# First hand-synchronised Bass version of the pre-LN sink-window attention block plus int8 linear, with split-fp16 matmuls and deferred per-engine instruction queues

A Trainium2 kernel in raw Bass, reviewed for correctness before it was run.

## The reference

~~~python
import numpy as np
import jax
import jax.numpy as jnp
def _softmax(x, axis=-1):
    return jax.nn.softmax(x, axis=axis)
def _gelu(x):
    return jax.nn.gelu(x, approximate=True)
def _silu(x):
    return jax.nn.silu(x)
def _sigmoid(x):
    return jax.nn.sigmoid(x)
def _layernorm(x, axis=-1, eps=1e-05):
    m = jnp.mean(x, axis=axis, keepdims=True)
    v = jnp.var(x, axis=axis, keepdims=True)
    return (x - m) / jnp.sqrt(v + eps)
def _scatter_add(tgt, idx, src, axis=0):
    return tgt.at[idx].add(src)
def _segment_sum(src, seg, n):
    return jax.ops.segment_sum(src, seg, n)
kernel_name = 'mk_seq_preln_d1_jaxref_r8_a25073'
def setup_inputs(seed: int=0):
    np.random.seed(seed)
    _w = jnp.asarray
    def _L0_attn_setup():
        import jax, jax.numpy as jnp
        import numpy as np
        N_HEADS = 16
        N_KV_HEADS = 4
        HEAD_DIM = 128
        D_MODEL = 256
        SINK = 4
        WINDOW = 32
        B, T = (2, 256)
        def _sink_window_mask(t: int) -> jnp.ndarray:
            pos = jnp.arange(t)
            q = pos[:, None]
            k = pos[None, :]
            return (k <= q) & ((k < SINK) | (k >= q - WINDOW + 1))
        def _masked_softmax(scores: jnp.ndarray, mask: jnp.ndarray) -> jnp.ndarray:
            floor = jnp.finfo(scores.dtype).min
            ms = jnp.where(mask, scores, floor)
            row_max = jnp.max(ms, axis=-1, keepdims=True)
            row_max = jnp.where(jnp.isfinite(row_max), row_max, jnp.zeros_like(row_max))
            ex = jnp.exp(ms - row_max) * mask.astype(scores.dtype)
            denom = jnp.maximum(jnp.sum(ex, axis=-1, keepdims=True), 1e-09)
            return ex / denom
        key = jax.random.key(seed)
        k0, k1, k2, k3, k4 = jax.random.split(key, 5)
        s = 1.0 / np.sqrt(D_MODEL)
        return {'x': jax.random.normal(k0, (B, T, D_MODEL), dtype=jnp.float32), 'wq': jax.random.normal(k1, (N_HEADS * HEAD_DIM, D_MODEL), dtype=jnp.float32) * s, 'wk': jax.random.normal(k2, (N_KV_HEADS * HEAD_DIM, D_MODEL), dtype=jnp.float32) * s, 'wv': jax.random.normal(k3, (N_KV_HEADS * HEAD_DIM, D_MODEL), dtype=jnp.float32) * s, 'wo': jax.random.normal(k4, (D_MODEL, N_HEADS * HEAD_DIM), dtype=jnp.float32) * s}
    _L0_attn_in = _L0_attn_setup()
    def _L0_ffn_setup():
        import jax, jax.numpy as jnp
        import numpy as np
        QMAX = 127.0
        QMIN = -128.0
        key = jax.random.key(seed)
        k1, k2, k3 = jax.random.split(key, 3)
        B, N, D, O = (4, 512, 256, 256)
        x = jax.random.normal(k1, (B, N, D), dtype=jnp.float32)
        weight = jax.random.normal(k2, (O, D), dtype=jnp.float32)
        bias = jax.random.normal(k3, (O,), dtype=jnp.float32)
        return {'x': x, 'weight': weight, 'bias': bias}
    _L0_ffn_in = _L0_ffn_setup()
    _d = {'L0_attn_x': _L0_attn_in['x'], 'L0_attn_wq': _L0_attn_in['wq'], 'L0_attn_wk': _L0_attn_in['wk'], 'L0_attn_wv': _L0_attn_in['wv'], 'L0_attn_wo': _L0_attn_in['wo'], 'L0_ffn_weight': _L0_ffn_in['weight'], 'L0_ffn_bias': _L0_ffn_in['bias']}
    _x0 = _d['L0_attn_x']
    _d['L0_attn_x'] = jax.random.normal(jax.random.fold_in(jax.random.key(seed), 1), (16, 256, 256), dtype=_x0.dtype)
    del _x0
    return _d
def reference(L0_attn_x, L0_attn_wq, L0_attn_wk, L0_attn_wv, L0_attn_wo, L0_ffn_weight, L0_ffn_bias):
    def _L0_attn_ref(x, wq, wk, wv, wo):
        import jax, jax.numpy as jnp
        import numpy as np
        N_HEADS = 16
        N_KV_HEADS = 4
        HEAD_DIM = 128
        D_MODEL = 256
        SINK = 4
        WINDOW = 32
        B, T = (2, 256)
        def _sink_window_mask(t: int) -> jnp.ndarray:
            pos = jnp.arange(t)
            q = pos[:, None]
            k = pos[None, :]
            return (k <= q) & ((k < SINK) | (k >= q - WINDOW + 1))
        def _masked_softmax(scores: jnp.ndarray, mask: jnp.ndarray) -> jnp.ndarray:
            floor = jnp.finfo(scores.dtype).min
            ms = jnp.where(mask, scores, floor)
            row_max = jnp.max(ms, axis=-1, keepdims=True)
            row_max = jnp.where(jnp.isfinite(row_max), row_max, jnp.zeros_like(row_max))
            ex = jnp.exp(ms - row_max) * mask.astype(scores.dtype)
            denom = jnp.maximum(jnp.sum(ex, axis=-1, keepdims=True), 1e-09)
            return ex / denom
        b, t, _ = x.shape
        group = N_HEADS // N_KV_HEADS
        q = (x @ wq.T).reshape(b, t, N_HEADS, HEAD_DIM).transpose(0, 2, 1, 3)
        k = (x @ wk.T).reshape(b, t, N_KV_HEADS, HEAD_DIM).transpose(0, 2, 1, 3)
        v = (x @ wv.T).reshape(b, t, N_KV_HEADS, HEAD_DIM).transpose(0, 2, 1, 3)
        k_full = jnp.repeat(k, group, axis=1)
        v_full = jnp.repeat(v, group, axis=1)
        scores = jnp.einsum('bhtd,bhsd->bhts', q, k_full) / np.sqrt(HEAD_DIM)
        mask = _sink_window_mask(t)[None, None, :, :]
        attn = _masked_softmax(scores.astype(jnp.float32), mask).astype(x.dtype)
        out = jnp.einsum('bhts,bhsd->bhtd', attn, v_full)
        out = out.transpose(0, 2, 1, 3).reshape(b, t, N_HEADS * HEAD_DIM)
        return out @ wo.T
    def _L0_ffn_ref(x, weight, bias):
        import jax, jax.numpy as jnp
        import numpy as np
        QMAX = 127.0
        QMIN = -128.0
        w_max = jnp.clip(jnp.max(jnp.abs(weight), axis=1, keepdims=True), 1e-08, None)
        w_scale = w_max / QMAX
        w_q = jnp.clip(jnp.round(weight / w_scale), QMIN, QMAX).astype(jnp.int8)
        w_scale = w_scale.squeeze(1).astype(jnp.float32)
        x_max = jnp.max(jnp.abs(x), axis=2, keepdims=True)
        x_scale = jnp.maximum(x_max / QMAX, 1e-12)
        x_q = jnp.clip(jnp.round(x / x_scale), QMIN, QMAX).astype(jnp.int8)
        acc = jnp.einsum('bnd,od->bno', x_q.astype(jnp.int32), w_q.astype(jnp.int32))
        y = acc.astype(jnp.float32) * x_scale.astype(jnp.float32) * w_scale[None, None, :]
        y = y + bias
        return y.astype(x.dtype)
    x = L0_attn_x
    x = x + _L0_attn_ref(_layernorm(x, axis=-1), L0_attn_wq, L0_attn_wk, L0_attn_wv, L0_attn_wo)
    x = x + _L0_ffn_ref(_layernorm(x, axis=-1), L0_ffn_weight, L0_ffn_bias)
    return x
_drawn_inputs = setup_inputs
def setup_inputs(seed=0):
    import zlib
    import numpy as np
    out = dict(_drawn_inputs(seed))
    spreads = {}
    factors = {}
    for name, (base, spread) in spreads.items():
        noise = np.random.default_rng([zlib.crc32(name.encode()), seed]).standard_normal(out[name].shape)
        drawn = base * np.exp(spread * noise) if base else spread * noise
        out[name] = jnp.asarray(drawn.astype(out[name].dtype))
    for name, factor in factors.items():
        out[name] = (out[name] * factor).astype(out[name].dtype)
    return out
~~~

## The kernel

A first version; none has passed the check yet.

The kernel runs layernorm, grouped-query attention with four sink keys and a 32-key window, the output projection, a second layernorm and an int8-style linear for 16 batches on one core. Near-fp32 accuracy comes from splitting each operand into fp16 high and low parts and issuing three products. Attention works on nine overlapping 32-query blocks against 64 gathered keys, so four heads fill 128 partitions. A `Streams` helper records closures per engine with semaphore events and replays them in one `Block`, software-pipelined over 64 (batch, group) units.

~~~python
from contextlib import ExitStack
import concourse.bass as bass
from concourse import mybir
F32 = mybir.dt.float32
F16 = mybir.dt.float16
BF16 = mybir.dt.bfloat16
I32 = mybir.dt.int32
ALU = mybir.AluOpType
ACT = mybir.ActivationFunctionType
AX = mybir.AxisListType
B, T, D = 16, 256, 256
H, KV, HD = 16, 4, 128
NT = 9
STEP, WIN, KEYS = 28, 32, 64
P_UP = 32768.0
MAGIC = 12582912.0
NU = B * KV
GROUPS = [(0, 3), (3, 6), (6, 9)]
class Streams:
    def __init__(self, nc, ctx):
        self.nc, self.ctx = nc, ctx
        self.queue = {e: [] for e in ("pe", "act", "dve", "pool", "sp")}
        self.sems, self.count, self.seen = {}, {}, {}
    def sem(self, name):
        if name not in self.sems:
            self.sems[name] = self.ctx.enter_context(self.nc.semaphore(name))
            self.count[name] = 0
        return self.sems[name]
    def wait(self, eng, events):
        for name, value in events:
            if self.seen.get((eng, name), 0) < value:
                self.seen[(eng, name)] = value
                s = self.sem(name)
                self.queue[eng].append(lambda e, s=s, v=value: e.wait_ge(s, v))
    def put(self, eng, make, after=(), sig=None, inc=1):
        self.wait(eng, after)
        if sig is None:
            self.queue[eng].append(make)
            return None
        s = self.sem(sig)
        self.count[sig] += inc
        self.queue[eng].append(lambda e: make(e).then_inc(s, inc))
        return (sig, self.count[sig])
    def run(self, eng, e):
        for f in self.queue[eng]:
            f(e)
def build(nc, x_d, wq_d, wk_d, wv_d, wo_d, wf_d, bias_d, mask_d, idh_d, idb_d, idf_d, out_d):
    with ExitStack() as ctx:
        def sb(name, shape, dt):
            return ctx.enter_context(nc.sbuf_tensor(name, shape, dt))
        S = Streams(nc, ctx)
        put = S.put
        X = sb("X", [128, 2 * B, D], F32)
        WqT = sb("WqT", [128, 2, 2, H * HD], F16)
        WkT = sb("WkT", [128, 2, 2, KV * HD], F16)
        WvT = sb("WvT", [128, 2, 2, KV * HD], F16)
        WoT = sb("WoT", [128, H, 2, D], F16)
        WfT = sb("WfT", [128, 2, D], BF16)
        wsrow = sb("wsrow", [128, D], F32)
        brow = sb("brow", [128, D], F32)
        mask = sb("mask", [128, NT, KEYS], F32)
        idh = sb("idh", [128, 128], F16)
        idb = sb("idb", [128, 128], BF16)
        idf = sb("idf", [128, 128], F32)
        big = sb("big", [128, 4096], F32)
        pool16 = sb("pool16", [128, 8192], F16)
        bighl = pool16[:, :].rearrange("p (l n) -> p l n", l=2)
        small = sb("small", [128, 2, 1024], F32)
        smallhl = sb("smallhl", [128, 2, 2, 1024], F16)
        wf = sb("wf", [128, 2, D], F32)
        wfr = sb("wfr", [128, 2, D], F32)
        wfi = sb("wfi", [128, 2, D], BF16)
        ones = sb("ones", [128, 128], F32)
        diag = sb("diag", [128, 2, 128], F32)
        am = sb("am", [128, 4], F32)
        amx = sb("amx", [128, 4], F32)
        up = sb("up", [128, 4], F32)
        dn = sb("dn", [128, 4], F32)
        esc = sb("esc", [128, 1], F32)
        nsc = sb("nsc", [128, 1], F32)
        osc = sb("osc", [128, 1], F32)
        ft = sb("ft", [128, 8], F32)
        cst = sb("cst", [128, 4], F32)
        st = sb("st", [128, 2, 2, 6], F32)
        mv = sb("mv", [128, 2, 2, 2], F32)
        rs = sb("rs", [128, 2, 2, 2], F32)
        xn = sb("xn", [128, 2, D], F32)
        xhl = sb("xhl", [128, 2, 2, D], F16)
        xT = sb("xT", [128, 2, 2, 2, T], F16)
        Qs = sb("Qs", [128, 2, 2, NT * 128], F16)
        Kw = sb("Kw", [128, 2, KV, 2, 8, KEYS], F16)
        Vn = sb("Vn", [128, 2, 2, 512], F16)
        VW0 = sb("VW0", [128, 8, 2, 512], F16)
        VW = [VW0[:, :, :, :], big[:, :].bitcast(F16).rearrange("p (w l n) -> p w l n", w=8, l=2)]
        Sm = sb("Sm", [128, NT, KEYS], F32)
        mx = sb("mx", [128, 2, NT], F32)
        nb = sb("nb", [128, 2, NT], F32)
        sm = sb("sm", [128, 2, NT], F32)
        sg = sb("sg", [128, 2, NT], F32)
        rr = sb("rr", [128, 2, NT], F32)
        E = sb("E", [128, 2, NT, KEYS], F32)
        Pn = small[:, :, 0:NT * KEYS].rearrange("p u (s k) -> p u s k", k=KEYS)
        PP = sb("PP", [128, 2, NT, 2, KEYS], F16)
        PT = sb("PT", [128, 2, 1024], F16)
        OT = pool16[:, 0:4096].rearrange("p (u l h t) -> p u l h t", u=2, l=2, h=4)
        st2 = sb("st2", [128, 2, 6], F32)
        mv2 = sb("mv2", [128, 2, 2], F32)
        rs2 = sb("rs2", [128, 2, 2], F32)
        fx = sb("fx", [128, 8], F32)
        xn2 = pool16[:, 7168:8192].bitcast(F32).rearrange("p (t d) -> p t d", t=2)
        xr = sb("xr", [128, 2, D], F32)
        xq = sb("xq", [128, 2, D], BF16)
        xqT = sb("xqT", [128, 2, T], BF16)
        y = pool16[:, 6144:7168].bitcast(F32).rearrange("p (t d) -> p t d", t=2)
        yo = pool16[:, 4096:6144].bitcast(F32).rearrange("p (u t d) -> p u t d", u=2, t=2)
        banks = [ctx.enter_context(nc.psum_tensor(f"ps{i}", [128, 512], F32)) for i in range(8)]
        free = {i: [] for i in range(8)}
        PROJ, SBANK, PTB, OBANK, OUTB = [0, 1], [2, 3], 4, [5, 6], 7
        turn = {"proj": 0, "o": 0, "w": 0}
        def next_bank(kind, pool):
            i = pool[turn[kind] % len(pool)]
            turn[kind] += 1
            return i
        def half(i, dt):
            return banks[i][:, :].bitcast(dt)
        def load(dst, src, name):
            return put("sp", lambda e: e.dma_start(dst, src), sig=name, inc=16)
        ld_idh = load(idh[:, :], idh_d, "ld_idh")
        ld_x = [None] * B
        x_v = x_d.rearrange("b (t p) d -> b p t d", p=128)
        out_v = out_d.rearrange("b (t p) d -> b p t d", p=128)
        def load_x(b):
            ld_x[b] = load(X[:, 2 * b:2 * b + 2, :], x_v[b], f"ld_x{b}")
        load_x(0)
        ld_k = load(small[:, 0, :].rearrange("p (t d) -> p t d", d=D), wk_d.rearrange("(t p) d -> p t d", p=128), "ld_k")
        ld_v = load(small[:, 1, :].rearrange("p (t d) -> p t d", d=D), wv_d.rearrange("(t p) d -> p t d", p=128), "ld_v")
        ld_q = load(big[:, :].rearrange("p (t d) -> p t d", d=D), wq_d.rearrange("(t p) d -> p t d", p=128), "ld_q")
        ld_mask = load(mask[:, :, :], mask_d, "ld_mask")
        ld_idb = load(idb[:, :], idb_d, "ld_idb")
        ld_idf = load(idf[:, :], idf_d, "ld_idf")
        ld_wf = load(wf[:, :, :], wf_d.rearrange("(t p) d -> p t d", p=128), "ld_wf")
        ld_b = load(brow[:, :], bass.AP(bias_d.tensor, bias_d.offset, [[0, 128], [1, D]]), "ld_b")
        for b in range(1, B):
            load_x(b)
        c_ev = put("dve", lambda e: e.memset(cst[:, 0:2], 1e-5), sig="cst")
        c_ev = put("dve", lambda e: e.memset(cst[:, 2:4], -0.5), sig="cst")
        ones_ev = put("dve", lambda e: e.memset(ones[:, :], 1.0), sig="cst")
        xt_ready, k_ready, vw_ready = {}, {}, {}
        last_xhl, xt_readers, kw_free, vn_free, vw_free = [], {0: [], 1: []}, {0: [], 1: []}, [], {0: [], 1: []}
        def rstd(dst, tmp, var, after, name):
            a = put("pool", lambda e: e.tensor_tensor(tmp, var, cst[:, 0:2], ALU.add), after=after + [c_ev], sig=name)
            return put("pool", lambda e: e.tensor_tensor(dst, tmp, cst[:, 2:4], ALU.pow), after=[a], sig=name)
        def ln_stats(b):
            p = b % 2
            for t in range(2):
                a = put("dve", lambda e, t=t: e.bn_stats(st[:, p, t, :], X[:, 2 * b + t, :]), after=[ld_x[b]], sig="ln_st")
                a = put("dve", lambda e, t=t: e.bn_aggr(mv[:, p, t, :], st[:, p, t, :]), after=[a], sig="ln_st")
            return rstd(rs[:, p, :, 0], rs[:, p, :, 1], mv[:, p, :, 1], [a], "ln_rs")
        def ln_norm(b, ev):
            nonlocal last_xhl
            p = b % 2
            for t in range(2):
                a = put("dve", lambda e, t=t: e.tensor_scalar(xn[:, t, :], X[:, 2 * b + t, :], mv[:, p, t, 0:1],
                                                              rs[:, p, t, 0:1], ALU.subtract, ALU.mult),
                        after=[ev] + xn_free, sig="ln_xn")
            h = put("act", lambda e: e.activation(xhl[:, :, 0, :], xn[:, :, :], ACT.Copy), after=[a] + last_xhl, sig="ln_h")
            lo = put("pool", lambda e: e.tensor_tensor(xhl[:, :, 1, :], xn[:, :, :], xhl[:, :, 0, :], ALU.subtract),
                     after=[h] + last_xhl, sig="ln_l")
            xn_free[:] = [lo]
            return [h, lo]
        xn_free = []
        def x_transpose(b, ev):
            nonlocal last_xhl
            i = next_bank("proj", PROJ)
            v = half(i, F16).rearrange("p (k l t) -> p k l t", k=2, l=2)
            S.wait("pe", ev + free[i] + [ld_idh])
            for k in range(2):
                for l in range(2):
                    for t in range(2):
                        last = k == 1 and l == 1 and t == 1
                        a = put("pe", lambda e, k=k, l=l, t=t: e.transpose(v[:, k, l, t * 128:t * 128 + 128],
                                                                           xhl[:, t, l, k * 128:k * 128 + 128], idh[:, :]),
                                sig="xt_ps" if last else None)
            last_xhl = [a]
            c = put("dve", lambda e: e.tensor_copy(xT[:, b % 2].rearrange("p k l t -> p (k l t)"), half(i, F16)),
                    after=[a] + xt_readers[b % 2], sig="xt")
            free[i] = [c]
            xt_ready[b] = c
        PAIRS = [(0, 0), (0, 1), (1, 0)]
        def k_proj(b):
            evs = []
            for f in range(2):
                i = next_bank("proj", PROJ)
                S.wait("pe", [xt_ready[b]] + w_ready["k"] + free[i])
                for j in range(2):
                    g = 2 * f + j
                    n = 0
                    for k in range(2):
                        for wl, xl in PAIRS:
                            n += 1
                            a = put("pe", lambda e, g=g, j=j, k=k, wl=wl, xl=xl, n=n: e.matmul(
                                banks[i][:, j * 256:j * 256 + 256], WkT[:, k, wl, g * 128:g * 128 + 128],
                                xT[:, b % 2, k, xl, :], start=(n == 1), stop=(n == 6)),
                                sig="k_ps" if (j == 1 and n == 6) else None)
                src = bass.AP(banks[i], 0, [[512, 128], [256, 2], [STEP, 8], [1, KEYS - 4]])
                snk = bass.AP(banks[i], 0, [[512, 128], [256, 2], [0, 8], [1, 4]])
                dst = [Kw[:, b % 2, 2 * f:2 * f + 2, l] for l in range(2)]
                put("act", lambda e, s=src, d=dst: e.activation(d[0][:, :, :, 4:KEYS], s, ACT.Copy),
                    after=[a] + kw_free[b % 2])
                h = put("act", lambda e, s=snk, d=dst: e.activation(d[0][:, :, :, 0:4], s, ACT.Copy), sig="k_h")
                put("dve", lambda e, s=src, d=dst: e.tensor_tensor(d[1][:, :, :, 4:KEYS], s, d[0][:, :, :, 4:KEYS],
                                                                   ALU.subtract), after=[h] + kw_free[b % 2])
                lo = put("dve", lambda e, s=snk, d=dst: e.tensor_tensor(d[1][:, :, :, 0:4], s, d[0][:, :, :, 0:4],
                                                                        ALU.subtract), sig="k_l")
                free[i] = [lo]
                evs.append(lo)
            k_ready[b] = [evs[-1]]
        def v_proj(b):
            nonlocal vn_free
            evs = []
            for t in range(2):
                i = next_bank("proj", PROJ)
                S.wait("pe", [xt_ready[b]] + w_ready["v"] + free[i])
                n = 0
                for k in range(2):
                    for xl, wl in PAIRS:
                        n += 1
                        a = put("pe", lambda e, t=t, k=k, wl=wl, xl=xl, n=n: e.matmul(
                            banks[i][:, :], xT[:, b % 2, k, xl, t * 128:t * 128 + 128], WvT[:, k, wl, :],
                            start=(n == 1), stop=(n == 6)), sig="v_ps" if n == 6 else None)
                h = put("act", lambda e, i=i, t=t: e.activation(Vn[:, t, 0, :], banks[i][:, :], ACT.Copy),
                        after=[a] + vn_free, sig="v_h")
                lo = put("dve", lambda e, i=i, t=t: e.tensor_tensor(Vn[:, t, 1, :], banks[i][:, :], Vn[:, t, 0, :],
                                                                    ALU.subtract), after=[h] + vn_free, sig="v_l")
                free[i] = [lo]
                evs.append(lo)
            p = b % 2
            S.wait("sp", [evs[-1]] + vw_free[p])
            name = f"vw{p}"
            def dma(dst, src):
                return put("sp", lambda e: e.dma_start(dst, src), sig=name, inc=16)
            pitch = 2 * 2 * 512
            for w in range(8):
                dma(VW[p][0:4, w, :, :], Vn[0:4, 0, :, :])
                dma(VW[p][64:68, w, 0, :], Vn[0:4, 0, 0, :])
            for w in range(8):
                k0 = STEP * w
                while k0 < STEP * w + 60:
                    k1 = min(STEP * w + 60, (k0 // 128 + 1) * 128)
                    r = 4 + k0 - STEP * w
                    t, q = k0 // 128, k0 % 128
                    n = k1 - k0
                    dma(VW[p][r:r + n, w, :, :], Vn[q:q + n, t, :, :])
                    a = dma(VW[p][64 + r:64 + r + n, w, 0, :], Vn[q:q + n, t, 0, :])
                    k0 = k1
            vn_free = [a]
            vw_ready[b] = a
        q_ready, qs_free, q_last = {}, {0: [], 1: []}, {}
        def q_fill(u, f):
            b, g = divmod(u, KV)
            p = u % 2
            i = next_bank("proj", PROJ)
            S.wait("pe", [xt_ready[b]] + w_ready["q"][:] + free[i])
            for j in range(2):
                h = 4 * g + 2 * f + j
                n = 0
                for k in range(2):
                    for wl, xl in PAIRS:
                        n += 1
                        a = put("pe", lambda e, h=h, j=j, k=k, wl=wl, xl=xl, n=n: e.matmul(
                            banks[i][:, j * 256:j * 256 + 256], WqT[:, k, wl, h * 128:h * 128 + 128],
                            xT[:, b % 2, k, xl, :], start=(n == 1), stop=(n == 6)),
                            sig="q_ps" if (j == 1 and n == 6) else None)
            if g == KV - 1 and f == 1:
                xt_readers[b % 2] = [a]
            src = bass.AP(banks[i], 0, [[512, 128], [256, 2], [STEP, NT], [1, 32]])
            dst = [bass.AP(Qs, ((p * 2 + l) * NT * 128) + 64 * f, [[4 * NT * 128, 128], [32, 2], [128, NT], [1, 32]])
                   for l in range(2)]
            hi = put("act", lambda e: e.activation(dst[0], src, ACT.Copy), after=[a] + qs_free[p], sig="q_h")
            lo = put("dve", lambda e: e.tensor_tensor(dst[1], src, dst[0], ALU.subtract), after=[hi] + qs_free[p], sig="q_l")
            free[i] = [lo]
            q_ready[u] = lo
        s_evs = {}
        sm_free, e_free, pn_free, pp_free = [], {0: [], 1: []}, {0: [], 1: []}, {0: [], 1: []}
        def scores(u):
            b, g = divmod(u, KV)
            p = u % 2
            for c, (s0, s1) in enumerate([(0, 5), (5, 9)]):
                i = SBANK[c]
                S.wait("pe", [q_ready[u]] + k_ready[b] + free[i])
                for s in range(s0, s1):
                    w = max(s - 1, 0)
                    for n, (ql, kl) in enumerate(PAIRS):
                        a = put("pe", lambda e, s=s, s0=s0, w=w, n=n, ql=ql, kl=kl, i=i: e.matmul(
                            banks[i][:, (s - s0) * KEYS:(s - s0 + 1) * KEYS], Qs[:, p, ql, s * 128:s * 128 + 128],
                            Kw[:, b % 2, g, kl, w, :], start=(n == 0), stop=(n == 2)),
                            sig="s_ps" if (s == s1 - 1 and n == 2) else None)
                m = put("dve", lambda e, i=i, s0=s0, s1=s1: e.tensor_tensor(
                    Sm[:, s0:s1, :], banks[i][:, 0:(s1 - s0) * KEYS].rearrange("p (s k) -> p s k", k=KEYS),
                    mask[:, s0:s1, :], ALU.add), after=[a, ld_mask] + sm_free, sig="s_m")
                free[i] = [m]
            qs_free[p] = [a]
            if g == KV - 1:
                kw_free[b % 2] = [a]
            r = put("dve", lambda e: e.tensor_reduce(mx[:, p, :], Sm[:, :, :], AX.X, ALU.max), after=[m], sig="s_mx")
            s_evs[u] = put("dve", lambda e: e.tensor_scalar(nb[:, p, :], mx[:, p, :], nsc[:, 0:1], -3.0e38, ALU.mult, ALU.max),
                           after=[r, scale_ev], sig="s_nb")
        def exps(u, s0, s1):
            nonlocal sm_free
            p = u % 2
            for s in range(s0, s1):
                a = put("act", lambda e, s=s: e.activation(E[:, p, s, :], Sm[:, s, :], ACT.Exp, bias=nb[:, p, s:s + 1],
                                                           scale=esc[:, 0:1], accum_out=sm[:, p, s:s + 1]),
                        after=[s_evs[u]] + e_free[p], sig="exp" if s == s1 - 1 else None)
            sm_free = [a]
            return a
        pp_ready = {}
        def probs(u, ev):
            p = u % 2
            a = put("dve", lambda e: e.tensor_scalar(sg[:, p, :], sm[:, p, :], 1e-9, 1.0 / P_UP, ALU.max, ALU.mult),
                    after=[ev], sig="p_r")
            a = put("dve", lambda e: e.reciprocal(rr[:, p, :], sg[:, p, :]), after=[a], sig="p_r")
            n = put("pool", lambda e: e.tensor_tensor(Pn[:, p], E[:, p],
                                                      rr[:, p, :].unsqueeze(2).to_broadcast([128, NT, KEYS]), ALU.mult),
                    after=[a] + pn_free[p], sig="p_n")
            e_free[p] = [n]
            h = put("act", lambda e: e.activation(PP[:, p, :, 0, :], Pn[:, p], ACT.Copy), after=[n] + pp_free[p], sig="p_h")
            lo = put("pool", lambda e: e.tensor_tensor(PP[:, p, :, 1, :], Pn[:, p], PP[:, p, :, 0, :], ALU.subtract),
                     after=[h] + pp_free[p], sig="p_l")
            pn_free[p] = [lo]
            pp_ready[u] = lo
        OFF = [0] + [128 + 112 * s for s in range(NT)]
        pt_ready, pt_free = {}, {0: [], 1: []}
        def p_transpose(u):
            p = u % 2
            v = half(PTB, F16)
            S.wait("pe", [pp_ready[u]] + free[PTB])
            for s in range(NT):
                mv_ap = idh[:, :] if s == 0 else idh[:, :].rearrange("p (h q) -> p h q", q=32)[:, :, 4:32]
                a = put("pe", lambda e, s=s, m=mv_ap: e.transpose(v[:, OFF[s]:OFF[s + 1]], PP[:, p, s].rearrange("p l k -> p (l k)"), m),
                        sig="pt_ps" if s == NT - 1 else None)
            pp_free[p] = [a]
            c = put("dve", lambda e: e.tensor_copy(PT[:, p, :], v), after=[a] + pt_free[p], sig="pt")
            free[PTB] = [c]
            pt_ready[u] = c
        o_ready, ot_free = {}, {0: [], 1: []}
        def pv(u, gi):
            b, g = divmod(u, KV)
            p = u % 2
            s0, s1 = GROUPS[gi]
            i = next_bank("o", OBANK)
            W = 28 * (s1 - s0) + (4 if gi == 0 else 0)
            q0 = 0 if gi == 0 else STEP * s0 + 4
            S.wait("pe", [pt_ready[u], vw_ready[b]] + free[i])
            for s in range(s0, s1):
                w = max(s - 1, 0)
                n = 32 if s == 0 else 28
                at = (0 if s == 0 else STEP * s + 4) - q0
                o = banks[i][:, 0:4 * W].rearrange("p (h q) -> p h q", q=W)[:, :, at:at + n]
                put("pe", lambda e, s=s, w=w, o=o: e.matmul(o, VW[b % 2][:, w, 0, g * 128:g * 128 + 128],
                                                            PT[:, p, OFF[s]:OFF[s + 1]], start=True, stop=False))
                a = put("pe", lambda e, s=s, w=w, o=o: e.matmul(o, VW[b % 2][0:64, w, 1, g * 128:g * 128 + 128],
                                                                PT[0:64, p, OFF[s]:OFF[s + 1]], start=False, stop=True),
                        sig="o_ps" if s == s1 - 1 else None)
            if gi == 2:
                pt_free[p] = [a]
                if g == KV - 1:
                    vw_free[b % 2] = [a]
            src = banks[i][:, 0:4 * W].rearrange("p (h q) -> p h q", q=W)
            hi = put("act", lambda e: e.activation(OT[:, p, 0, :, q0:q0 + W], src, ACT.Copy, scale=1.0 / P_UP),
                     after=[a] + ot_free[p], sig="o_h")
            lo = put("dve", lambda e: e.scalar_tensor_tensor(OT[:, p, 1, :, q0:q0 + W], src, 1.0 / P_UP,
                                                             OT[:, p, 0, :, q0:q0 + W], ALU.mult, ALU.subtract),
                     after=[hi] + ot_free[p], sig="o_l")
            free[i] = [lo]
            o_ready[u] = lo
        out_done = {}
        def out_proj(u):
            b, g = divmod(u, KV)
            p = u % 2
            S.wait("pe", [o_ready[u]] + w_ready["o"] + (free[OUTB] if g == 0 else []))
            first = g == 0
            for h in range(4):
                for t in range(2):
                    for ol, wl in PAIRS:
                        last = h == 3 and t == 1 and (ol, wl) == PAIRS[-1]
                        a = put("pe", lambda e, h=h, t=t, ol=ol, wl=wl, first=first, last=last: e.matmul(
                            banks[OUTB][:, t * 256:t * 256 + 256], OT[:, p, ol, h, t * 128:t * 128 + 128],
                            WoT[:, 4 * g + h, wl, :], start=first, stop=(last and g == KV - 1), skip_group_check=True),
                            sig="out_ps" if last else None)
                        first = False
            ot_free[p] = [a]
            out_done[u] = a
        ffn = {}
        def ffn_quant(b):
            x2 = X[:, 2 * b:2 * b + 2, :]
            a = put("dve", lambda e: e.scalar_tensor_tensor(x2, banks[OUTB][:, :].rearrange("p (t d) -> p t d", t=2), osc[:, 0:1],
                                                            x2, ALU.mult, ALU.add),
                    after=[out_done[KV * b + 3], oscale_ev], sig="f_x2")
            free[OUTB] = [a]
            for t in range(2):
                c = put("dve", lambda e, t=t: e.bn_stats(st2[:, t, :], X[:, 2 * b + t, :]), after=[a], sig="f_st")
                c = put("dve", lambda e, t=t: e.bn_aggr(mv2[:, t, :], st2[:, t, :]), after=[c], sig="f_st")
            r = rstd(rs2[:, :, 0], rs2[:, :, 1], mv2[:, :, 1], [c], "f_rs")
            return r
        def ffn_quant2(b, r):
            for t in range(2):
                c = put("dve", lambda e, t=t: e.tensor_scalar(xn2[:, t, :], X[:, 2 * b + t, :], mv2[:, t, 0:1],
                                                              rs2[:, t, 0:1], ALU.subtract, ALU.mult), after=[r] + ffn["xn2_free"], sig="f_xn")
            c = put("dve", lambda e: e.tensor_reduce(fx[:, 0:2], xn2[:, :, :], AX.X, ALU.max, apply_absolute_value=True),
                    after=[c], sig="f_s")
            c = put("dve", lambda e: e.tensor_scalar(fx[:, 2:4], fx[:, 0:2], 1.0 / 127.0, 1e-12, ALU.mult, ALU.max),
                    after=[c], sig="f_s")
            xs = put("dve", lambda e: e.reciprocal(fx[:, 4:6], fx[:, 2:4]), after=[c], sig="f_s")
            for t in range(2):
                c = put("dve", lambda e, t=t: e.tensor_scalar(xr[:, t, :], xn2[:, t, :], fx[:, 4 + t:5 + t], MAGIC,
                                                              ALU.mult, ALU.add), after=[xs], sig="f_xr")
            c = put("dve", lambda e: e.tensor_scalar(xq[:, :, :], xr[:, :, :], MAGIC, 127.0, ALU.subtract, ALU.min),
                    after=[c] + ffn.get("xq_free", []), sig="f_xq")
            return c
        def ffn_t(b, ev):
            i = next_bank("proj", PROJ)
            v = half(i, BF16)[:, 0:512].rearrange("p (k t) -> p k t", k=2)
            S.wait("pe", [ev, ld_idb] + free[i])
            for k in range(2):
                for t in range(2):
                    a = put("pe", lambda e, k=k, t=t: e.transpose(v[:, k, t * 128:t * 128 + 128],
                                                                  xq[:, t, k * 128:k * 128 + 128], idb[:, :]),
                            sig="f_tps" if (k == 1 and t == 1) else None)
            ffn["xq_free"] = [a]
            c = put("dve", lambda e: e.tensor_copy(xqT[:, :, :], v), after=[a] + ffn.get("xqT_free", []), sig="f_t")
            free[i] = [c]
            return c
        def ffn_mm(b, ev):
            i = next_bank("proj", PROJ)
            S.wait("pe", [ev] + w_ready["f"] + free[i])
            for t in range(2):
                for k in range(2):
                    a = put("pe", lambda e, t=t, k=k: e.matmul(banks[i][:, t * 256:t * 256 + 256], xqT[:, k, t * 128:t * 128 + 128],
                                                               WfT[:, k, :], start=(k == 0), stop=(k == 1)),
                            sig="f_ps" if (t == 1 and k == 1) else None)
            ffn["xqT_free"] = [a]
            for t in range(2):
                c = put("dve", lambda e, t=t: e.scalar_tensor_tensor(y[:, t, :], banks[i][:, t * 256:t * 256 + 256],
                                                                     fx[:, 2 + t:3 + t], wsrow[:, :], ALU.mult, ALU.mult),
                        after=[a, wsrow_ev] + ffn.get("y_free", []), sig="f_y")
            free[i] = [c]
            p = b % 2
            z = put("pool", lambda e: e.tensor_tensor(yo[:, p], y[:, :, :], brow[:, :].unsqueeze(1).to_broadcast([128, 2, D]),
                                                      ALU.add), after=[c, ld_b] + ffn.get(("yo_free", p), []), sig="f_o")
            ffn["y_free"] = [z]
            z = put("pool", lambda e: e.tensor_tensor(yo[:, p], yo[:, p], X[:, 2 * b:2 * b + 2, :], ALU.add), after=[z], sig="f_o")
            o = put("sp", lambda e: e.dma_start(out_v[b], yo[:, p]), after=[z], sig=f"out{p}", inc=16)
            ffn[("yo_free", p)] = [o]
        w_ready = {}
        scale_ev = oscale_ev = wsrow_ev = None
        def scale_of(c, src, ev):
            a = put("dve", lambda e: e.tensor_reduce(am[:, c:c + 1], src, AX.X, ALU.max, apply_absolute_value=True), after=[ev], sig="w_s")
            a = put("pool", lambda e: e.partition_all_reduce(amx[:, c:c + 1], am[:, c:c + 1], 128, bass.bass_isa.ReduceOp.max),
                    after=[a], sig="w_ar")
            a = put("dve", lambda e: e.tensor_scalar(amx[:, c:c + 1], amx[:, c:c + 1], 1e-30, 1e30, ALU.max, ALU.min), after=[a], sig="w_s")
            a = put("dve", lambda e: e.tensor_scalar(dn[:, c:c + 1].bitcast(I32), amx[:, c:c + 1].bitcast(I32), 0x7F800000, None,
                                                     ALU.bitwise_and), after=[a], sig="w_s")
            a = put("dve", lambda e: e.tensor_scalar(dn[:, c:c + 1], dn[:, c:c + 1], 1.0 / 64.0, None, ALU.mult), after=[a], sig="w_s")
            return put("dve", lambda e: e.reciprocal(up[:, c:c + 1], dn[:, c:c + 1]), after=[a], sig="w_s")
        def split(hi, lo, src, c, after):
            h = put("act", lambda e: e.activation(hi, src, ACT.Copy, scale=up[:, c:c + 1]), after=after, sig="w_h")
            return put("dve", lambda e: e.scalar_tensor_tensor(lo, src, up[:, c:c + 1], hi, ALU.mult, ALU.subtract), after=[h] + after, sig="w_l")
        WP = [0, 1, 2, 3, 4]
        flip = [0]
        def w_bank(parts, dst, after, name):
            i = next_bank("w", WP)
            v = half(i, F16)
            S.wait("pe", after + free[i] + [ld_idh])
            for n, src in enumerate(parts):
                a = put("pe", lambda e, n=n, src=src: e.transpose(v[:, n * 128:n * 128 + 128], src, idh[:, :]),
                        sig="w_ps" if n == len(parts) - 1 else None)
            flip[0] += 1
            shaped = v if len(dst.shape) == 2 else v.rearrange("p (k l t) -> p k l t", k=2, l=2)
            if flip[0] % 2:
                c = put("act", lambda e: e.copy(dst, shaped), after=[a], sig="w_ta_" + name)
            else:
                c = put("dve", lambda e: e.tensor_copy(dst, shaped), after=[a], sig="w_td_" + name)
            free[i] = [c]
            return a, c
        def rows_t(hl, wt, n, ev, name):
            got = {}
            for j in range(n // 2):
                parts = [hl[:, l, (2 * j + t) * D + k * 128:(2 * j + t) * D + k * 128 + 128]
                         for k in range(2) for l in range(2) for t in range(2)]
                a, c = w_bank(parts, wt[:, :, :, 256 * j:256 * j + 256], ev, name)
                got[c[0]] = c
            return a, list(got.values())
        c0 = ln_stats(0)
        lnev = ln_norm(0, c0)
        se = scale_of(1, small[:, 0, :], ld_k)
        kl_ev = split(smallhl[:, 0, 0, :], smallhl[:, 0, 1, :], small[:, 0, :], 1, [se])
        se = scale_of(2, small[:, 1, :], ld_v)
        vl_ev = split(smallhl[:, 1, 0, :], smallhl[:, 1, 1, :], small[:, 1, :], 2, [se])
        x_transpose(0, lnev)
        _, w_ready["k"] = rows_t(smallhl[:, 0], WkT, 4, [kl_ev], "k")
        _, w_ready["v"] = rows_t(smallhl[:, 1], WvT, 4, [vl_ev], "v")
        v_proj(0)
        k_proj(0)
        sq = scale_of(0, big[:, :], ld_q)
        a = put("dve", lambda e: e.tensor_tensor(ft[:, 0:1], dn[:, 0:1], dn[:, 1:2], ALU.mult), after=[sq], sig="w_s")
        a = put("dve", lambda e: e.tensor_scalar(esc[:, :], ft[:, 0:1], 1.0 / (HD ** 0.5), None, ALU.mult), after=[a], sig="w_s")
        scale_ev = put("dve", lambda e: e.tensor_scalar(nsc[:, :], esc[:, :], -1.0, None, ALU.mult), after=[a], sig="w_s")
        ql_ev = split(bighl[:, 0, :], bighl[:, 1, :], big[:, :], 0, [sq])
        last_t, w_ready["q"] = rows_t(bighl, WqT, 16, [ql_ev], "q")
        ld_o = put("sp", lambda e: e.dma_start(big[:, :].rearrange("p (t d) -> p t d", t=2), wo_d.rearrange("(t p) d -> p t d", p=128)),
                   after=[ql_ev], sig="ld_o", inc=16)
        so = scale_of(3, big[:, :], ld_o)
        oscale_ev = put("dve", lambda e: e.tensor_tensor(osc[:, :], dn[:, 2:3], dn[:, 3:4], ALU.mult), after=[so], sig="w_s")
        ol_ev = split(bighl[:, 0, :], bighl[:, 1, :], big[:, :], 3, [so, last_t])
        got = {}
        for j in range(H // 2):
            parts = [bighl[:, l, t * 2048 + h * 128:t * 2048 + h * 128 + 128]
                     for h in (2 * j, 2 * j + 1) for l in range(2) for t in range(2)]
            wo_t, c = w_bank(parts, WoT[:, 2 * j:2 * j + 2].rearrange("p h l o -> p (h l o)"), [ol_ev], "o")
            got[c[0]] = c
        w_ready["o"] = list(got.values())
        vw_free[1] = [ol_ev]
        pn_free[0] = pn_free[1] = [vl_ev]
        ot_free[0] = ot_free[1] = [wo_t]
        ffn["y_free"] = ffn["xn2_free"] = [wo_t]
        ffn[("yo_free", 0)] = ffn[("yo_free", 1)] = [wo_t]
        a = put("dve", lambda e: e.tensor_reduce(ft[:, 2:4], wf[:, :, :], AX.X, ALU.max, apply_absolute_value=True), after=[ld_wf], sig="wf")
        a = put("dve", lambda e: e.tensor_scalar(ft[:, 2:4], ft[:, 2:4], 1e-8, None, ALU.max), after=[a], sig="wf")
        a = put("dve", lambda e: e.tensor_scalar(ft[:, 4:6], ft[:, 2:4], 1.0 / 127.0, None, ALU.mult), after=[a], sig="wf")
        a = put("dve", lambda e: e.scalar_tensor_tensor(ft[:, 6:8], ft[:, 4:6], -128.0, ft[:, 2:4], ALU.mult, ALU.add), after=[a], sig="wf")
        a = put("dve", lambda e: e.tensor_tensor(ft[:, 6:8], ft[:, 6:8], ft[:, 4:6], ALU.add), after=[a], sig="wf")
        a = put("dve", lambda e: e.scalar_tensor_tensor(ft[:, 4:6], ft[:, 6:8], 1.0 / 127.0, ft[:, 4:6], ALU.mult, ALU.add), after=[a], sig="wf")
        ws = a
        a = put("dve", lambda e: e.reciprocal(ft[:, 6:8], ft[:, 4:6]), after=[a], sig="wf")
        for t in range(2):
            c = put("dve", lambda e, t=t: e.tensor_scalar(wfr[:, t, :], wf[:, t, :], ft[:, 6 + t:7 + t], MAGIC, ALU.mult, ALU.add),
                    after=[a], sig="wf")
        wi = put("dve", lambda e: e.tensor_scalar(wfi[:, :, :], wfr[:, :, :], MAGIC, 127.0, ALU.subtract, ALU.min), after=[c], sig="wf")
        for t in range(2):
            dg = put("dve", lambda e, t=t: e.tensor_scalar(diag[:, t, :], idf[:, :], ft[:, 4 + t:5 + t], None, ALU.mult),
                     after=[ws, ld_idf], sig="wf")
        i = next_bank("w", WP)
        v = half(i, BF16)[:, 0:512].rearrange("p (k o) -> p k o", k=2)
        S.wait("pe", [wi, ld_idb] + free[i])
        for k in range(2):
            for t in range(2):
                a = put("pe", lambda e, k=k, t=t: e.transpose(v[:, k, t * 128:t * 128 + 128], wfi[:, t, k * 128:k * 128 + 128], idb[:, :]),
                        sig="wf_ps" if (k == 1 and t == 1) else None)
        c = put("dve", lambda e: e.tensor_copy(WfT[:, :, :], v), after=[a], sig="wf")
        free[i] = [c]
        w_ready["f"] = [c]
        j = next_bank("w", WP)
        a = put("pe", lambda e: e.matmul(banks[j][:, 0:256], ones[:, :], diag[:, :, :].rearrange("p t o -> p (t o)"), start=True, stop=True),
                after=[dg, ones_ev] + free[j], sig="wf_ps")
        wsrow_ev = put("dve", lambda e: e.tensor_copy(wsrow[:, :], banks[j][:, 0:256]), after=[a], sig="wf")
        free[j] = [wsrow_ev]
        q_fill(0, 0)
        q_fill(0, 1)
        hold = {}
        for t in range(NU + 8):
            b, g = divmod(t, KV)
            if t < NU:
                scores(t)
            if 0 <= t - 6 and (t - 6) % KV == 0 and (t - 6) // KV < B:
                hold["fq"] = ffn_quant((t - 6) // KV)
            if t < NU:
                exps(t, 0, 5)
            if t + 1 < NU:
                q_fill(t + 1, 0)
            if t < NU:
                ev = exps(t, 5, NT)
            if t + 1 < NU:
                q_fill(t + 1, 1)
            if t < NU:
                probs(t, ev)
            if b + 1 < B and t < NU:
                if g == 0:
                    hold["ln"] = ln_stats(b + 1)
                    hold["ln"] = ln_norm(b + 1, hold["ln"])
                if g == 1:
                    x_transpose(b + 1, hold["ln"])
                if g == 2:
                    v_proj(b + 1)
                if g == 3 and t + 1 < NU:
                    pass
            if 0 <= t - 6 and (t - 6) % KV == 0 and (t - 6) // KV < B:
                hold["fq"] = ffn_quant2((t - 6) // KV, hold["fq"])
            if 0 <= t - 7 and (t - 7) % KV == 0 and (t - 7) // KV < B:
                hold["ft"] = ffn_t((t - 7) // KV, hold["fq"])
            if 0 <= t - 1 < NU:
                p_transpose(t - 1)
            if 0 <= t - 2 < NU:
                out_proj(t - 2)
            if 0 <= t - 7 and (t - 7) % KV == 0 and (t - 7) // KV < B:
                ffn_mm((t - 7) // KV, hold["ft"])
            if g == 2 and b + 1 < B and t < NU:
                k_proj(b + 1)
            if 0 <= t - 1 < NU:
                for gi in range(3):
                    pv(t - 1, gi)
        S.wait("sp", ffn[("yo_free", 0)] + ffn[("yo_free", 1)])
        block = ctx.enter_context(nc.Block())
        @block.sync
        def _(e):
            S.run("sp", e)
        @block.gpsimd
        def _(e):
            S.run("pool", e)
        @block.scalar
        def _(e):
            S.run("act", e)
        @block.vector
        def _(e):
            S.run("dve", e)
        @block.tensor
        def _(e):
            S.run("pe", e)
def constants(np):
    m = np.full((128, NT, KEYS), -1.0e38, np.float32)
    for s in range(NT):
        k0 = STEP * max(s - 1, 0)
        for i in range(32):
            q = STEP * s + i
            keys = list(range(4)) + list(range(k0, k0 + 60))
            for c, k in enumerate(keys):
                if k <= q and (c < 4 or (k >= 4 and k >= q - WIN + 1)):
                    m[i::32, s, c] = 0.0
    eye = np.eye(128, dtype=np.float32)
    return m, eye
_INS = ["L0_attn_x", "L0_attn_wq", "L0_attn_wk", "L0_attn_wv", "L0_attn_wo", "L0_ffn_weight", "L0_ffn_bias"]
def kernel(**inputs):
    import numpy as np
    import concourse.bacc as bacc
    from concourse.bass_utils import run_bass_kernel_spmd as run
    nc = bacc.Bacc("TRN2", target_bir_lowering=False, num_devices=1)
    arrays, args = {}, []
    mask, eye = constants(np)
    given = [(n, np.ascontiguousarray(inputs[n]), mybir.dt.float32) for n in _INS]
    half_eye = np.eye(128, dtype=np.float16)
    bf = mybir.dt.np(mybir.dt.bfloat16)
    given += [("mask", mask, F32), ("idh", half_eye, F16), ("idb", np.eye(128, dtype=bf), BF16), ("idf", eye, F32)]
    for name, a, dt in given:
        arrays[f"in_{name}"] = a
        args.append(nc.dram_tensor(f"in_{name}", a.shape, dt, kind="ExternalInput").ap())
    args.append(nc.dram_tensor("out_0", (B, T, D), F32, kind="ExternalOutput").ap())
    build(nc, *args)
    r = run(nc, [arrays], core_ids=[0])
    return r.results[0]["out_0"]
~~~

## The check

The check is the build for the chip, then a run in the instruction-level simulator with its race detector on. The run must end, and the outputs must be finite and agree with the reference within bounds. The ways it can end:

A. it passes
B. a data race: two accesses to the same memory (SBUF, PSUM or DRAM) that nothing orders, a PSUM bank conflict among them
C. a semaphore race: a wait that different increments can meet, or an increment or clear that is not ordered with a wait and can change what the wait sees
D. deadlock or hang: instructions wait on each other for ever, whether the build finds the cycle, the simulator stops, or the run times out
E. NaN or inf turns up in an output or on the way
F. wrong values: finite, but they differ from the reference by more than the check allows
G. a read of memory that was never written or still holds another tile's data, or an access out of bounds
H. the build refuses the kernel: no space, an operand or instruction that the hardware rules do not allow, or a check of the builder such as low-precision accumulation
I. the chip stops the program with an error

## The review, before the run

**Least trusted place: `k_proj` and `v_proj`.** `put` stores `make` in a queue, and nothing is emitted until `S.run` replays it inside the `Block`. Any loop variable a closure uses must therefore be bound as a default.

`scores` binds `i=i`, and so do the two evacuations in `v_proj`. The projection matmuls do not. In `v_proj` the closure is `lambda e, t=t, k=k, wl=wl, xl=xl, n=n: e.matmul(banks[i][:, :], ...`, with `i = next_bank(...)` reassigned for each `t`. `k_proj` has the same form per `f`, while its `src` and `snk` views are built eagerly. At replay, both iterations write the second iteration's bank, but the evacuations read the intended ones.

**Bank trace.** `x_transpose(0)` takes bank 0. `v_proj(0)` picks bank 1 for t=0 and bank 0 for t=1. `k_proj(0)` picks 1, then 0. Replayed, all four matmul sets land in bank 0.

- v, t=0: PE writes bank 0. Earlier users are covered by `xt_ready` and by the later ACT event in `w_ready["v"]`. ACT then reads bank 1, which still holds fp16 transposes of wk. Read as fp32, these give large garbage that can overflow to inf in fp16 `Vn`.
- v, t=1: PE writes bank 0. ACT (`v_h`=2) and DVE (`v_l`=2) read it.
- k, f=0: PE waits on `xt_ready`, `w_ready["k"]` and `free[1]`, which is `v_l`≥1. It then writes bank 0. The readers of bank 0 finish at `v_l`=2, and nothing in that wait covers them.

A matmul therefore writes bank 0 while ACT or DVE may still be reading it for V. The PSUM page of the Trainium skill says such a same-bank, same-quadrant overlap is not arbitrated. A race detector should report an unordered write against a read. Even without the report, half of K and V would be wrong in every batch.

**Checked and found sound**
- Other closures: `q_fill`, `w_bank`, `ffn_t`, `ffn_mm` and `x_transpose` set `i` once per call; `pv` binds `o`.
- Semaphores: each name is incremented by one engine or one DMA family. `vw{p}` gains 36 DMAs × 16 = 576 per batch, and PE waits on the full total. The next refill waits on `vw_free`.
- - `Sm`, `E`, `sm`, `nb`, `rr`: `sm_free`, `e_free` and the ACT/DVE/Pool chain order reuse, across u and u+1 for `Sm` and across u and u+2 for the rest.
- Aliases: `big` as `VW[1]` waits on `ol_ev`; `Pn` over `small` waits on `vl_ev`; `OT`, `yo`, `y` and `xn2` over `pool16` wait on `wo_t`.
- - PSUM groups: outside `out_proj`, several groups share a bank but run one after another. `out_proj` sets start only on the first matmul of g=0, so the t=1 columns overwrite on cleared bits.
- Windows: for s≥1 only queries 28s+4 to 28s+31 are kept, and they need keys from 28s-27; the window begins at 28s-28. Every row sees a sink key.
- - `v_proj` never writes `VW` low rows 64–127, and only `[0:64, w, 1]` is read.
- SBUF: about 206 KiB against about 208 KiB usable; tight but fitting.
- Progress: PE order asks for nothing produced later, so no deadlock.

**Smaller doubts.** Gpsimd `ALU.pow`, `partition_all_reduce`, the column-selecting identity in `p_transpose`, and `ACT.Copy` with a tensor scale could be refused by the build. Inf in `Vn` could be reported before the race if intermediate values are checked.

A 3%, B 64%, C 2%, D 2%, E 10%, F 6%, G 2%, H 10%, I 1%.

Forecast: B

## The result

The version produced NaN or inf.

~~~text
NonfiniteError: Vn has 20828 nonfinite elements, 31.781005859375%
~~~

## The repair

A later version passed the same check. Against the failing version:

~~~diff
--- before.py
+++ after.py
@@ -198,7 +198,7 @@
                     for k in range(2):
                         for wl, xl in PAIRS:
                             n += 1
-                            a = put("pe", lambda e, g=g, j=j, k=k, wl=wl, xl=xl, n=n: e.matmul(
+                            a = put("pe", lambda e, i=i, g=g, j=j, k=k, wl=wl, xl=xl, n=n: e.matmul(
                                 banks[i][:, j * 256:j * 256 + 256], WkT[:, k, wl, g * 128:g * 128 + 128],
                                 xT[:, b % 2, k, xl, :], start=(n == 1), stop=(n == 6)),
                                 sig="k_ps" if (j == 1 and n == 6) else None)
@@ -225,7 +225,7 @@
                 for k in range(2):
                     for xl, wl in PAIRS:
                         n += 1
-                        a = put("pe", lambda e, t=t, k=k, wl=wl, xl=xl, n=n: e.matmul(
+                        a = put("pe", lambda e, i=i, t=t, k=k, wl=wl, xl=xl, n=n: e.matmul(
                             banks[i][:, :], xT[:, b % 2, k, xl, t * 128:t * 128 + 128], WvT[:, k, wl, :],
                             start=(n == 1), stop=(n == 6)), sig="v_ps" if n == 6 else None)
                 h = put("act", lambda e, i=i, t=t: e.activation(Vn[:, t, 0, :], banks[i][:, :], ACT.Copy),
@@ -329,18 +329,17 @@
                      after=[h] + pp_free[p], sig="p_l")
             pn_free[p] = [lo]
             pp_ready[u] = lo
-        OFF = [0] + [128 + 112 * s for s in range(NT)]
         pt_ready, pt_free = {}, {0: [], 1: []}
         def p_transpose(u):
             p = u % 2
             v = half(PTB, F16)
             S.wait("pe", [pp_ready[u]] + free[PTB])
-            for s in range(NT):
-                mv_ap = idh[:, :] if s == 0 else idh[:, :].rearrange("p (h q) -> p h q", q=32)[:, :, 4:32]
-                a = put("pe", lambda e, s=s, m=mv_ap: e.transpose(v[:, OFF[s]:OFF[s + 1]], PP[:, p, s].rearrange("p l k -> p (l k)"), m),
-                        sig="pt_ps" if s == NT - 1 else None)
+            for s in reversed(range(NT)):
+                a = put("pe", lambda e, s=s: e.transpose(v.rearrange("p (h q) -> p h q", h=4)[:, :, STEP * s:STEP * s + 32],
+                                                         PP[:, p, s].rearrange("p l k -> p (l k)"), idh[:, :]),
+                        sig="pt_ps" if s == 0 else None)
             pp_free[p] = [a]
-            c = put("dve", lambda e: e.tensor_copy(PT[:, p, :], v), after=[a] + pt_free[p], sig="pt")
+            c = put("dve", lambda e: e.tensor_copy(PT[:, p], v), after=[a] + pt_free[p], sig="pt")
             free[PTB] = [c]
             pt_ready[u] = c
         o_ready, ot_free = {}, {0: [], 1: []}
@@ -357,10 +356,12 @@
                 n = 32 if s == 0 else 28
                 at = (0 if s == 0 else STEP * s + 4) - q0
                 o = banks[i][:, 0:4 * W].rearrange("p (h q) -> p h q", q=W)[:, :, at:at + n]
-                put("pe", lambda e, s=s, w=w, o=o: e.matmul(o, VW[b % 2][:, w, 0, g * 128:g * 128 + 128],
-                                                            PT[:, p, OFF[s]:OFF[s + 1]], start=True, stop=False))
-                a = put("pe", lambda e, s=s, w=w, o=o: e.matmul(o, VW[b % 2][0:64, w, 1, g * 128:g * 128 + 128],
-                                                                PT[0:64, p, OFF[s]:OFF[s + 1]], start=False, stop=True),
+                q1 = 0 if s == 0 else STEP * s + 4
+                pt = PT[:, p].rearrange("p (h q) -> p h q", h=4)[:, :, q1:q1 + n]
+                put("pe", lambda e, pt=pt, w=w, o=o: e.matmul(o, VW[b % 2][:, w, 0, g * 128:g * 128 + 128],
+                                                            pt, start=True, stop=False))
+                a = put("pe", lambda e, pt=pt, w=w, o=o: e.matmul(o, VW[b % 2][0:64, w, 1, g * 128:g * 128 + 128],
+                                                                pt[0:64], start=False, stop=True),
                         sig="o_ps" if s == s1 - 1 else None)
             if gi == 2:
                 pt_free[p] = [a]
~~~

## Which parts matter

Each of these was run through the same check:

- the repair without its part at lines 332 to 332 (from `OFF = [0] + [128 + 112 * s for s in range(NT)]`) of the failing version: passed the check
- only the part of the repair at lines 228 to 228 (from `a = put("pe", lambda e, t=t, k=k, wl=wl, xl=xl, n=n: e.matmul(`) of the failing version: failed with a data race ("PsumBankConflict: PSUM bank conflict (core 0): Activation READ(ps0) and the earlier PE WRITE(ps0) both use PSUM bank 0, partitions 0-31, and nothing orders them: the earlier instruction is PE instruction #57 and engine Activation is only synchronized with PE instructions through #52. Two engines may not access one 2048-byte PSUM bank within the same 32-partition quadrant at the same time, reads included and whether or not their bytes overlap (here partitions 0-127 on PE and 0-127 on Activation): the bank is one single-ported RAM per partition and the har")
- the repair without its part at lines 201 to 201 (from `a = put("pe", lambda e, g=g, j=j, k=k, wl=wl, xl=xl, n=n: e.matmul(`) of the failing version: failed with a data race ("PsumBankConflict: PSUM bank conflict (core 0): Activation READ(ps0) and the earlier PE WRITE(ps0) both use PSUM bank 0, partitions 0-31, and nothing orders them: the earlier instruction is PE instruction #57 and engine Activation is only synchronized with PE instructions through #52. Two engines may not access one 2048-byte PSUM bank within the same 32-partition quadrant at the same time, reads included and whether or not their bytes overlap (here partitions 0-127 on PE and 0-127 on Activation): the bank is one single-ported RAM per partition and the har")
- only the part of the repair at lines 201 to 201 (from `a = put("pe", lambda e, g=g, j=j, k=k, wl=wl, xl=xl, n=n: e.matmul(`) of the failing version: produced NaN or inf, as before
- only the part of the repair at lines 338 to 343 (from `for s in range(NT):`) of the failing version: produced NaN or inf, as before
- only the part of the repair at lines 360 to 363 (from `put("pe", lambda e, s=s, w=w, o=o: e.matmul(o, VW[b % 2][:, w, 0, g * `) of the failing version: produced NaN or inf, as before

## Why

**Cause.** `put` only stores closures, and `S.run` replays them after all Python loops have ended. The matmul closure in `v_proj`, `lambda e, t=t, k=k, wl=wl, xl=xl, n=n: e.matmul(`, names `banks[i]` but does not bind `i`. At replay `i` holds its last value from that `v_proj` call. `k_proj` has the same omission. The evacuations do use the intended bank: `v_proj` binds `i=i` there, and `k_proj` builds `src` and `snk` eagerly.

**How inf reaches `Vn`.** `x_transpose(0)` takes projection bank 0, so `v_proj(0)` takes bank 1 for t=0 and bank 0 for t=1. Both sets of matmuls replay into bank 0. After the first set ACT copies `banks[1]` into `Vn[:, 0, 0, :]`. Bank 1 was last written by the second `w_bank` call of `rows_t(smallhl[:, 0], WkT, ...)`, which left fp16 transposes of wk, half high parts and half low parts.

Read as fp32, the upper fp16 of each word supplies the exponent. A 5-bit field f and the top three mantissa bits m become 8f+m. From 143 (2^16) upward the value exceeds fp16's largest finite 65504. 143 = 8·17+7 means an fp16 magnitude of at least 7.5.

The wk values have sigma 1/16, and their largest magnitude over 131072 draws is almost certainly between 0.25 and 0.5. So `up` is 256 and the scaled sigma is 16. About 64% of the high parts reach 7.5, and no low part does. The expected share is about 32%. The tool says 31.78%, and 20828 elements at that share means 65536 in all, one [128, 512] slice of `Vn`.

**Why this comes before the bank conflict.** `k_proj`'s first matmuls wait on `free[1]`, the first `v_l`, which itself waits on the first `v_h`. The bad ACT write is therefore always ahead of them.

**The repair.** Adding `i=i` in `v_proj` puts t=0 into bank 1, which ACT reads. With that line alone the inf is gone and the check stops at a bank conflict on ps0. Leaving only the `k_proj` line out of the repair gives the same conflict.

Without counting waits, PE issues 8 x transposes, 16 for wk, 16 for wv and 12 V matmuls, 52 in all. #52 is then the last V matmul, which ACT's t=1 read waits for, and #57 falls in `k_proj`'s f=0 set, misdirected into bank 0. Adding `i=i` there restores the bank that `free[i]` guards. By the code, the two lines cure the wrong-bank fault; they do not hide it.

The `k_proj` line alone still gives NaN or inf, so it does not touch the reported failure. Removing `OFF` is not needed: the repair without that part passed. The new `p_transpose` layout and the matching `pv` reads have no part in this error; each alone still gave NaN or inf.

**Not settled.** Whether the two `i=i` bindings alone would pass was not run. Every part run with the old transpose and `pv` layout stopped for another reason, or may have stopped before reaching it. So it is open whether the column-selecting identity in `p_transpose` is a second fault.

## On a chip

The harm is real on a chip, because by the code the wrong bank number is in the emitted instructions: V for t=0 of batch 0 would come from leftover weight transposes, whatever the checker says. The PSUM page of the Trainium skill adds that an overlap such as the later one on bank 0, if the accesses coincide, is not arbitrated, raises a collision error, and can give colliding readers wrong data. How the chip itself converts such overflowing values to fp16 is not shown.

## The review in hindsight

The review named the cause, both unbound closures, traced the banks correctly, and even wrote that the leftover transposes "give large garbage that can overflow to inf in fp16 `Vn`". It still forecast B, with E at 10%.

The step that went wrong is the choice of which consequence comes first: "A matmul therefore writes bank 0 while ACT or DVE may still be reading it for V." That conflict is real, and appears once the `v_proj` line is fixed. But the review had just noted that k f=0 waits for "`free[1]`, which is `v_l`≥1". In `v_proj` that event has `after=[h] + vn_free`, and `h` is the ACT copy that writes the garbage into `Vn`. So the non-finite write must precede the conflicting matmuls.

"can overflow" was also left without numbers. The weight scale and the fp16 bit layout give about a third of the slice as inf, which makes the overflow all but certain. The review left the rest to "if intermediate values are checked", although outcome E in the check's list already counts NaN or inf "in an output or on the way".

## What to carry to other kernels

When closures are queued and replayed later, check that every loop variable they use is bound at creation, bank indices included; a producer and consumer that bind differently can use different banks. When one fault has several consequences, follow the semaphore chain to see which must happen first. Stale fp16 bits read as fp32 can be sized from the exponent fields; here that estimate matched the reported share of non-finite elements.
